# A change to a kernel

A Trainium2 kernel in Tile. Each change is traced through the code before it is run; then its result is given, and at the end why.

## The inputs

From the reference program:

~~~python
kernel_name = 'mk_seq_preln_d2_jaxref_r4_440ab6'
~~~

The reference program's inputs, by name, type and shape:

~~~text
L0_attn_x: float32 [8, 512, 256]
L0_attn_gamma: float32 [256]
L0_attn_beta: float32 [256]
L0_attn_w_qkv: float32 [768, 256]
L0_ffn_w_gate: float32 [704, 256]
L0_ffn_w_up: float32 [704, 256]
L0_ffn_w_down: float32 [256, 704]
L1_attn_Wq: float32 [256, 256]
L1_attn_bq: float32 [256]
L1_attn_Wk: float32 [256, 256]
L1_attn_bk: float32 [256]
L1_attn_Wv: float32 [256, 256]
L1_attn_bv: float32 [256]
L1_attn_Wo: float32 [256, 256]
L1_attn_bo: float32 [256]
L1_ffn_w_gate: int32 [768, 256]
L1_ffn_w_up: int32 [768, 256]
L1_ffn_w_down: int32 [256, 768]
~~~

## The kernel

This version passes the check below.

~~~python
from contextlib import ExitStack
import numpy as np
import concourse.bass as bass
import concourse.tile as tile
from concourse import mybir
from concourse.masks import make_identity
from concourse._compat import with_exitstack
F32 = mybir.dt.float32
BF16 = mybir.dt.bfloat16
I32 = mybir.dt.int32
U16 = mybir.dt.uint16
AF = mybir.ActivationFunctionType
ALU = mybir.AluOpType
AX = mybir.AxisListType
P = 128
B, S, D = 8, 512, 256
H, HD = 16, 16
HP = 32
NT = S // P
NE = D // P
NC = 4
NB = 3
NX = 6
KF = 96
QS = (0, 0, 0, 1, 1, 2)
KS = (0, 1, 2, 0, 1, 0)
F1, F2 = 704, 768
WIN = 64
BAND = P + WIN
EPS = 1e-5
NEG = -1e30
QSCALE = HD ** -0.5
DOWN = 1.0 - 2.0**-24
ONES = float(np.array([0x3F803F80], np.uint32).view(np.float32)[0])
@with_exitstack
def tile_two_layers(
    ctx: ExitStack,
    tc: tile.TileContext,
    x: bass.AP,
    gamma: bass.AP,
    beta: bass.AP,
    w_qkv_t: bass.AP,
    w_gate: bass.AP,
    w_up: bass.AP,
    w_down: bass.AP,
    wq: bass.AP,
    bq: bass.AP,
    wk: bass.AP,
    bk: bass.AP,
    wv: bass.AP,
    bv: bass.AP,
    wo: bass.AP,
    bo: bass.AP,
    w_gate2_t: bass.AP,
    w_up2_t: bass.AP,
    w_down2_t: bass.AP,
    out: bass.AP,
):
    nc = tc.nc
    ctx.enter_context(nc.allow_non_contiguous_dma(reason="biases as columns"))
    const = ctx.enter_context(tc.tile_pool(name="const", bufs=1))
    wp = tc.alloc_tile_pool(name="weights0", bufs=1, side="right")
    xp = ctx.enter_context(tc.tile_pool(name="resid", bufs=1))
    small = ctx.enter_context(tc.tile_pool(name="small", bufs=4))
    ps2 = ctx.enter_context(tc.tile_pool(name="ps2", bufs=3, space=bass.MemoryType.PSUM))
    ps1 = ctx.enter_context(tc.tile_pool(name="ps1", bufs=2, space=bass.MemoryType.PSUM))
    hbm = ctx.enter_context(tc.tile_pool(name="hbm", bufs=3, space=bass.MemoryType.DRAM))
    def psum2(name):
        return ps2.tile([P, 2, 512], F32, tag="pair", name=name)
    def psum1(name):
        return ps1.tile([P, 512], F32, tag="one", name=name)
    X = []
    for b in range(B):
        X.append(xp.tile([P, NT, D], F32, tag=f"x{b}", name=f"x{b}"))
    def load_x(b):
        nc.sync.dma_start(X[b], x[b].rearrange("(t p) e -> p t e", p=P))
    for t in range(NT):
        nc.sync.dma_start(X[0][:, t, :], x[0, t * P : (t + 1) * P, :])
    qkv_raw = wp.tile([P, NE, 3 * D], F32, tag="raw", name="qkv_raw")
    w3 = w_qkv_t.rearrange("(c p) f -> p c f", p=P)
    for i in range(3):
        nc.scalar.dma_start(qkv_raw[:, :, i * D : (i + 1) * D], w3[:, :, i * D : (i + 1) * D])
    gcol = const.tile([P, NE], F32, tag="gcol", name="gcol")
    bcol = const.tile([P, NE], F32, tag="bcol", name="bcol")
    nc.gpsimd.dma_start(gcol, gamma.rearrange("(c p) -> p c", p=P))
    nc.gpsimd.dma_start(bcol, beta.rearrange("(c p) -> p c", p=P))
    for b in range(1, B):
        load_x(b)
    ident = const.tile([P, P], F32, tag="ident", name="ident")
    make_identity(nc, ident)
    ident_b = const.tile([P, P], BF16, tag="identb", name="ident_b")
    nc.vector.tensor_copy(ident_b, ident)
    mhalf = const.tile([P, NT], F32, tag="mhalf", name="mhalf")
    nc.gpsimd.memset(mhalf, -0.5)
    def keep(t, pattern, base, mult):
        nc.gpsimd.affine_select(
            out=t, in_=t, compare_op=ALU.is_ge, fill=NEG, base=base,
            pattern=pattern, channel_multiplier=mult,
        )
    cmask = const.tile([P, 4, P], BF16, tag="cmask", name="cmask")
    nc.gpsimd.memset(cmask, 0.0)
    keep(cmask, [[0, 4], [-1, P]], 0, 1)
    cmask_t = const.tile([P, 4, P], BF16, tag="cmaskt", name="cmask_t")
    nc.gpsimd.memset(cmask_t, 0.0)
    keep(cmask_t, [[0, 4], [1, P]], 0, -1)
    turn = [0]
    def evacuate(dst, src):
        turn[0] += 1
        if turn[0] % 2:
            nc.scalar.copy(dst, src)
        else:
            nc.vector.tensor_copy(dst, src)
    def layernorm(dst, src, tag, scalar=False, twice=False, pinned=False):
        st = small.tile([P, NT, 6], F32, tag="st", name=f"st_{tag}")
        mv = small.tile([P, NT, 2], F32, tag="mv", name=f"mv_{tag}")
        for t in range(NT):
            ins = nc.vector.bn_stats(st[:, t, :], src[:, t, :])
            if pinned:
                tc.keep_in_program_order(ins)
            nc.vector.bn_aggr(mv[:, t, :], st[:, t, :])
        ve = small.tile([P, NT], F32, tag="ve", name=f"ve_{tag}")
        nc.vector.tensor_scalar(ve, mv[:, :, 1], EPS, None, ALU.add)
        rs = small.tile([P, NT], F32, tag="rs", name=f"rs_{tag}")
        if twice:
            nc.vector.scalar_tensor_tensor(ve, ve, EPS, mv[:, :, 1], ALU.mult, ALU.add)
        nc.gpsimd.tensor_tensor(rs, ve, mhalf, ALU.pow)
        if scalar:
            mr = small.tile([P, NT], F32, tag="mr", name=f"mr_{tag}")
            nc.vector.scalar_tensor_tensor(mr, mv[:, :, 0], -1.0, rs, ALU.mult, ALU.mult)
        for t in range(NT):
            if scalar:
                nc.scalar.activation(
                    dst[:, t, :], src[:, t, :], AF.Identity,
                    bias=mr[:, t : t + 1], scale=rs[:, t : t + 1],
                )
            else:
                nc.vector.tensor_scalar(
                    dst[:, t, :], src[:, t, :], mv[:, t, 0:1], rs[:, t : t + 1],
                    ALU.subtract, ALU.mult,
                )
    def transposed(dst, src, tag, cs=range(NE), cols=None, pinned=False):
        for c in cs:
            pt = psum1(f"pt_{tag}_{c}")
            for t in range(NT):
                ins = nc.tensor.transpose(
                    pt[:, t * P : (t + 1) * P], src[:, t, c * P : (c + 1) * P], ident
                )
                if pinned:
                    tc.keep_in_program_order(ins)
            if cols is None:
                evacuate(dst[:, c, :], pt)
            else:
                nc.scalar.activation(
                    dst[:, c, :], pt, AF.Identity, bias=cols[1][:, c : c + 1],
                    scale=cols[0][:, c : c + 1],
                )
    def quantize(pool, dst, src, rows, nb, tag, exact):
        full = [rows, nb, 16]
        def wide(t):
            return t.unsqueeze(2).to_broadcast(full)
        def tmp(what, dt=F32):
            t = pool.tile([P, 1024], dt, tag=what, name=f"{what}_{tag}")
            return t[:rows, : nb * 16]
        def blocks(t):
            return t.rearrange("p (n k) -> p n k", k=16)
        def stat(what):
            t = pool.tile([P, 64], F32, tag=what, name=f"{what}_{tag}")
            return t[:rows, :nb]
        am, sc, rc = stat("am"), stat("sc"), stat("rc")
        first = nc.vector.tensor_reduce(am, src, AX.X, ALU.max, apply_absolute_value=True)
        if tag == "wg0":
            tc.keep_in_program_order(first)
        sixth = 1.0 / 6.0
        xn = tmp("xn")
        if not exact:
            nc.vector.tensor_scalar(sc, am, sixth, 1e-12, ALU.mult, ALU.max)
            nc.vector.reciprocal(rc, sc)
            nc.vector.tensor_scalar(rc, rc, DOWN, None, ALU.mult)
            nc.gpsimd.tensor_tensor(blocks(xn), src, wide(rc), ALU.mult)
            yield
        else:
            r0, sh, sl = stat("r0"), stat("sh"), stat("sl")
            yield
            nc.vector.tensor_scalar(sc, am, sixth, None, ALU.mult)
            nc.vector.scalar_tensor_tensor(r0, sc, -4.0, am, ALU.mult, ALU.add)
            nc.vector.scalar_tensor_tensor(r0, sc, -2.0, r0, ALU.mult, ALU.add)
            nc.vector.scalar_tensor_tensor(sc, r0, sixth, sc, ALU.mult, ALU.add)
            yield
            nc.vector.tensor_scalar(sc, sc, 1e-12, None, ALU.max)
            nc.vector.reciprocal(rc, sc)
            nc.vector.tensor_scalar(
                sh.bitcast(I32), sc.bitcast(I32), -256, None, ALU.bitwise_and
            )
            nc.vector.tensor_tensor(sl, sc, sh, ALU.subtract)
            yield
            q8, pr = tmp("q8", BF16), tmp("pr")
            nc.vector.tensor_tensor(blocks(q8), src, wide(rc), ALU.mult)
            yield
            nc.gpsimd.tensor_tensor(blocks(pr), blocks(q8), wide(sh), ALU.mult)
            nc.vector.tensor_tensor(blocks(xn), src, blocks(pr), ALU.subtract)
            yield
            nc.gpsimd.tensor_tensor(blocks(pr), blocks(q8), wide(sl), ALU.mult)
            nc.vector.tensor_tensor(xn, xn, pr, ALU.subtract)
            yield
            nc.gpsimd.tensor_tensor(blocks(xn), blocks(xn), wide(rc), ALU.mult)
            nc.vector.tensor_tensor(xn, xn, q8, ALU.add)
            yield
            nc.vector.tensor_scalar(xn, xn, DOWN, None, ALU.mult)
            nc.vector.tensor_scalar(xn.bitcast(I32), xn.bitcast(I32), 1, None, ALU.bitwise_or)
            yield
        mg = tmp("mg", BF16)
        top = xn.bitcast(U16).rearrange("p (n k) -> p n k", k=2)[:, :, 1]
        nc.vector.tensor_scalar(
            mg.bitcast(U16), top, 0x7F80, 0x0040, ALU.bitwise_and, ALU.bitwise_or
        )
        nc.vector.tensor_scalar(mg, mg, 1.5, float(2**22), ALU.max, ALU.mult)
        yield
        nc.vector.tensor_tensor(xn, xn, mg, ALU.add)
        yield
        nc.vector.tensor_tensor(mg, xn, mg, ALU.subtract)
        nc.gpsimd.tensor_tensor(dst, blocks(mg), wide(sc), ALU.mult)
        yield
    tail = [[]]
    own = const.tile([P, 8], F32, tag="own", name="own")
    nc.gpsimd.memset(own, 0.0)
    for a in range(3):
        nc.gpsimd.affine_select(
            out=own, in_=own, compare_op=ALU.not_equal, fill=ONES, base=-KF - 4 * a,
            pattern=[[0, 2], [-1, 4]], channel_multiplier=1,
        )
    VP = []
    for n in range(2):
        v = const.tile([P, NT, H, HP], F32, tag=f"vp{n}", name=f"vp{n}")
        (nc.gpsimd if n else nc.vector).memset(v, 0.0)
        nc.gpsimd.memset(v[:, :, :, HD : HD + 1], 1.0)
        VP.append(v)
    wmask = const.tile([P, 2, BAND], BF16, tag="wmask", name="wmask")
    nc.gpsimd.memset(wmask, 0.0)
    keep(wmask, [[0, 2], [1, BAND]], -1, -1)
    keep(wmask, [[0, 2], [-1, BAND]], WIN, 1)
    wmask0 = const.tile([P, 2, BAND], BF16, tag="wmask0", name="wmask0")
    nc.gpsimd.tensor_copy(wmask0, wmask)
    keep(wmask0[:, 0, :], [[1, BAND]], -WIN, 0)
    wmask_t = const.tile([P, 2, BAND], BF16, tag="wmaskt", name="wmask_t")
    nc.gpsimd.memset(wmask_t, 0.0)
    keep(wmask_t, [[0, 2], [1, BAND]], 0, -1)
    keep(wmask_t, [[0, 2], [-1, BAND]], WIN - 1, 1)
    def pin(ins):
        tc.keep_in_program_order(ins)
    def attention(ap, banded, norm, spin, wq_s, wk_s, wv_s, qcol, kcol, bv_bc, post, filler):
        QQ, KK = [], []
        for n in range(NB):
            QQ.append(ap.tile([P, 8, S], BF16, tag=f"qq{n}", name=f"qq{n}_{int(banded)}", bufs=1))
            k = ap.tile([P, 8, S], BF16, tag=f"kk{n}", name=f"kk{n}_{int(banded)}", bufs=1)
            nc.vector.tensor_copy(
                k[KF:].bitcast(F32), own[KF:].unsqueeze(2).to_broadcast([32, 8, S // 2])
            )
            KK.append(k)
        xT = {}
        def values(b, t2):
            vp = VP[b % 2]
            pv = psum1(f"pv_{b}_{t2}")
            for t in (t2, t2 + 1):
                for e in range(NE):
                    pin(nc.tensor.matmul(
                        pv[:, (t - t2) * D : (t - t2 + 1) * D],
                        lhsT=xT[b][:, e, t * P : (t + 1) * P], rhs=wv_s[:, e, :],
                        start=(e == 0), stop=(e == NE - 1),
                    ))
            for t in (t2, t2 + 1):
                src = pv[:, (t - t2) * D : (t - t2 + 1) * D].rearrange("p (h d) -> p h d", d=HD)
                if bv_bc is None:
                    nc.scalar.copy(vp[:, t, :, 0:HD], src)
                else:
                    nc.vector.tensor_tensor(
                        vp[:, t, :, 0:HD], src,
                        bv_bc.rearrange("p (h d) -> p h d", d=HD), ALU.add,
                    )
        def pieces(b, m, w, col, name):
            pp = psum1(f"p{name}_{b}_{m}")
            for e in range(NE):
                pin(nc.tensor.matmul(
                    pp, lhsT=w[:, e, m * P : (m + 1) * P], rhs=xT[b][:, e, :],
                    start=(e == 0), stop=(e == NE - 1),
                ))
            t = ap.tile([P, 3, S], BF16, tag=f"{name}p", name=f"{name}p_{b}_{m}")
            r = ap.tile([P, S], F32, tag="rem", name=f"{name}r_{b}_{m}")
            if col is None:
                nc.scalar.copy(t[:, 0], pp)
                nc.vector.tensor_tensor(r, pp, t[:, 0], ALU.subtract)
            else:
                nc.scalar.activation(t[:, 0], pp, AF.Identity, bias=col[:, m : m + 1])
                nc.vector.scalar_tensor_tensor(
                    r, pp, col[:, m : m + 1], t[:, 0], ALU.add, ALU.subtract
                )
            nc.gpsimd.tensor_copy(t[:, 1], r)
            nc.gpsimd.tensor_tensor(t[:, 2], r, t[:, 1], ALU.subtract)
            return t
        FAR = {}
        def store(t, name):
            far = hbm.tile([3, HD, 8, S], BF16, tag=name[0], name=f"{name}_hbm{int(banded)}")
            for a in range(3):
                nc.sync.dma_start(far[a].rearrange("d h n -> h d n"), t[:, a])
            return far
        def fetch(dst, slots, far):
            s = 0
            while s < 6:
                e = s + 1
                while e < 6 and slots[e] == slots[e - 1] + 1:
                    e += 1
                nc.sync.dma_start(
                    dst[HD * s : HD * e],
                    far[slots[s] : slots[s] + e - s].rearrange("a d h n -> (a d) h n"),
                )
                s = e
        def load_q(u):
            b, m = u
            FAR[u, 0] = store(pieces(b, m, wq_s, qcol, "q"), f"q{b}_{m}")
        def load_k(u):
            b, m = u
            FAR[u, 1] = store(pieces(b, m, wk_s, kcol, "k"), f"k{b}_{m}")
        def land(u):
            n = (2 * u[0] + u[1]) % NB
            fetch(QQ[n], QS, FAR.pop((u, 0)))
            fetch(KK[n], KS, FAR.pop((u, 1)))
        def turned(b, c):
            if c == 0:
                xT[b] = ap.tile([P, NE, S], F32, tag="yT", name=f"yT{int(banded)}_{b}", bufs=1)
            spin(b, c, xT[b])
        units = [(b, m) for b in range(B) for m in range(2)]
        quads = [(b, m, g) for b, m in units for g in range(2)]
        MX, MROWS = {}, {}
        def scores(i):
            b, m, g = quads[i]
            n = (2 * b + m) % NB
            q, k = QQ[n], KK[n]
            hs = [4 * g + j for j in range(4)]
            mx = MX[i] = small.tile([P, NT, 4], F32, tag="mx", name=f"mx_{b}_{m}_{g}")
            def causal(t, js):
                w = (t + 1) * P
                per = 512 // w
                sc = psum2(f"s_{b}_{m}_{g}_{js[0]}_{t}")
                for i0 in range(0, len(js), per):
                    part = js[i0 : i0 + per]
                    bank = sc[:, i0 // per, : len(part) * w]
                    for a, j in enumerate(part):
                        pin(nc.tensor.matmul(
                            bank[:, a * w : (a + 1) * w],
                            lhsT=q[:KF, hs[j], t * P : w], rhs=k[:KF, hs[j], :w],
                            start=(a == 0), stop=False, skip_group_check=True,
                        ))
                    pin(nc.tensor.matmul(
                        bank.rearrange("p (i k) -> p i k", k=w)[:, :, t * P :],
                        lhsT=ident_b, rhs=cmask[:, : len(part), :],
                        start=False, stop=True, skip_group_check=True,
                    ))
                dst = mx[:, t, js[0] : js[0] + len(js)]
                if len(js) <= per:
                    src = sc[:, 0, : len(js) * w].rearrange("p (i k) -> p i k", k=w)
                else:
                    src = sc[:, :, : per * w].rearrange("p a (i k) -> p a i k", k=w)
                    dst = dst.rearrange("p (a i) -> p a i", i=per)
                nc.vector.tensor_reduce(dst, src, AX.X, ALU.max)
            def band(t2, js):
                sc = psum2(f"s_{b}_{m}_{g}_{js[0]}_{t2}")
                mask = wmask0 if t2 == 0 else wmask
                for a, j in enumerate(js):
                    pin(nc.tensor.matmul(
                        sc[:, a, : 2 * BAND], lhsT=ident_b,
                        rhs=mask.rearrange("p a k -> p (a k)"), start=True, stop=False,
                    ))
                    for t in (t2, t2 + 1):
                        lo = max(0, t * P - WIN)
                        to = (t - t2) * BAND + lo - (t * P - WIN)
                        pin(nc.tensor.matmul(
                            sc[:, a, to : (t - t2 + 1) * BAND],
                            lhsT=q[:KF, hs[j], t * P : (t + 1) * P],
                            rhs=k[:KF, hs[j], lo : (t + 1) * P],
                            start=False, stop=(t == t2 + 1),
                        ))
                nc.vector.tensor_reduce(
                    mx[:, t2 : t2 + 2, js[0] : js[0] + 2].rearrange("p t j -> p j t"),
                    sc[:, :, : 2 * BAND].rearrange("p j (t k) -> p j t k", k=BAND),
                    AX.X, ALU.max,
                )
            if banded:
                return [
                    lambda t2=t2, j=j: band(t2, [j, j + 1]) for t2 in range(0, NT, 2) for j in (0, 2)
                ]
            return [
                lambda t=t, js=list(range(j, j + size)): causal(t, js)
                for t, size in ((3, 2), (2, 2), (1, 4), (0, 4)) for j in range(0, 4, size)
            ]
        def maxima(i):
            b, m, g = quads[i]
            mx = MX.pop(i)
            pc = small.tile([P, NT, 3, 4], BF16, tag="mxp", name=f"mxp_{b}_{m}_{g}")
            r = small.tile([P, NT, 4], F32, tag="mxr", name=f"mxr_{b}_{m}_{g}")
            nc.vector.tensor_scalar(pc[:, :, 0, :], mx, -1.0, None, ALU.mult)
            nc.vector.scalar_tensor_tensor(r, mx, -1.0, pc[:, :, 0, :], ALU.mult, ALU.subtract)
            nc.vector.tensor_copy(pc[:, :, 1, :], r)
            nc.vector.tensor_tensor(pc[:, :, 2, :], r, pc[:, :, 1, :], ALU.subtract)
            MROWS[i] = pc
        def max_rows(i):
            b, m, g = quads[i]
            pc = MROWS.pop(i)
            q = QQ[(2 * b + m) % NB]
            pm = psum1(f"pm_{b}_{m}_{g}")
            for t in range(NT):
                pin(nc.tensor.matmul(
                    pm[KF : KF + 12, t * P : (t + 1) * P],
                    lhsT=pc[:, t].rearrange("p a h -> p (a h)"), rhs=ident_b,
                    start=True, stop=True,
                ))
            rows = q[KF : KF + 12, 4 * g : 4 * g + 4]
            nc.scalar.copy(rows[:, 0], pm[KF : KF + 12])
            nc.vector.tensor_copy(rows[:, 1:], rows[:, 0:1].to_broadcast([12, 3, S]))
        class Outputs:
            def __init__(self, i):
                b, m, g = self.at = quads[i]
                self.n = (2 * b + m) % NB
                self.c = 2 * m + g
                self.hs = [4 * g + j for j in range(4)]
                self.ex = {}
                self.o = None
            def tiles(self):
                if banded:
                    return [
                        lambda t2=t2, j=j: self.band(t2, [j, j + 1])
                        for t2 in range(0, NT, 2) for j in (0, 2)
                    ]
                return [
                    lambda t=t, js=list(range(j, j + size)): self.causal(t, js)
                    for t, size in ((0, 2), (1, 2), (2, 4), (3, 4)) for j in range(0, 4, size)
                ]
            def causal(self, t, js):
                b, m, g = self.at
                q, k = QQ[self.n], KK[self.n]
                w = S - t * P
                per = 512 // w
                sc = psum2(f"t_{b}_{self.c}_{js[0]}_{t}")
                for i0 in range(0, len(js), per):
                    part = js[i0 : i0 + per]
                    bank = sc[:, i0 // per, : len(part) * w]
                    for a, j in enumerate(part):
                        pin(nc.tensor.matmul(
                            bank[:, a * w : (a + 1) * w],
                            lhsT=k[: KF + 12, self.hs[j], t * P : (t + 1) * P],
                            rhs=q[: KF + 12, self.hs[j], t * P : S],
                            start=(a == 0), stop=False, skip_group_check=True,
                        ))
                    pin(nc.tensor.matmul(
                        bank.rearrange("p (i k) -> p i k", k=w)[:, :, :P],
                        lhsT=ident_b, rhs=cmask_t[:, : len(part), :],
                        start=False, stop=True, skip_group_check=True,
                    ))
                ex = ap.tile(
                    [P, 2, 512], F32, tag="ex", name=f"ex_{b}_{self.c}_{js[0]}_{t}", bufs=NX
                )
                banks = (len(js) + per - 1) // per
                used = min(per, len(js)) * w
                nc.scalar.activation(
                    ex[:, :banks, :used], sc[:, :banks, :used], AF.Exp, scale=QSCALE
                )
                for a, j in enumerate(js):
                    self.ex[t, j] = ex[:, a // per, (a % per) * w : (a % per + 1) * w]
            def band(self, t2, js):
                b, m, g = self.at
                q, k = QQ[self.n], KK[self.n]
                sc = psum2(f"t_{b}_{self.c}_{js[0]}_{t2}")
                w = min(2 * BAND, BAND + S - (t2 + 1) * P)
                for a, j in enumerate(js):
                    pin(nc.tensor.matmul(
                        sc[:, a, :w], lhsT=ident_b,
                        rhs=wmask_t.rearrange("p a k -> p (a k)")[:, :w],
                        start=True, stop=False,
                    ))
                    for t in (t2, t2 + 1):
                        hi = min(S, t * P + BAND)
                        pin(nc.tensor.matmul(
                            sc[:, a, (t - t2) * BAND : (t - t2) * BAND + hi - t * P],
                            lhsT=k[: KF + 12, self.hs[j], t * P : (t + 1) * P],
                            rhs=q[: KF + 12, self.hs[j], t * P : hi],
                            start=False, stop=(t == t2 + 1),
                        ))
                ex = ap.tile(
                    [P, 2, 512], F32, tag="ex", name=f"ex_{b}_{self.c}_{js[0]}_{t2}", bufs=NX
                )
                nc.scalar.activation(ex[:, :, :w], sc[:, :, :w], AF.Exp, scale=QSCALE)
                for a, j in enumerate(js):
                    for t in (t2, t2 + 1):
                        self.ex[t, j] = ex[:, a, (t - t2) * BAND :]
            def sums(self, ts):
                b, m, g = self.at
                c = self.c
                vp = VP[b % 2]
                if self.o is None:
                    self.o = psum1(f"po_{b}_{c}")
                for t in ts:
                    if banded:
                        runs = [(t, 0, P, t == 0)]
                        if t:
                            runs.append((t - 1, P, WIN, True))
                    else:
                        runs = [(t, 0, S - t * P, t == NT - 1)]
                    for kt, x0, w, last in runs:
                        for j in range(4):
                            pin(nc.tensor.matmul(
                                self.o[HP * j : HP * (j + 1), t * P : t * P + w],
                                lhsT=vp[:, kt, 4 * c + j, :], rhs=self.ex[kt, j][:, x0 : x0 + w],
                                start=(kt == t if banded else t == 0), stop=last,
                            ))
            def copy(self):
                b, m, g = self.at
                self.oT = ap.tile([P, S], F32, tag="oT", name=f"oT_{b}_{self.c}", bufs=2)
                nc.scalar.copy(self.oT, self.o)
            def finish(self):
                b, m, g = self.at
                c = self.c
                pt = psum1(f"pot_{b}_{c}")
                for t in range(NT):
                    pin(nc.tensor.transpose(
                        pt[:, t * P : (t + 1) * P], self.oT[:, t * P : (t + 1) * P], ident
                    ))
                ptv = pt.rearrange("p (t j d) -> p t j d", t=NT, j=4)
                rz = small.tile([P, NT, 4], F32, tag="rz", name=f"rz_{b}_{c}")
                nc.vector.reciprocal(rz, ptv[:, :, :, HD])
                post(b, c, ptv[:, :, :, 0:HD], rz.unsqueeze(3).to_broadcast([P, NT, 4, HD]))
        count = [0]
        def step():
            count[0] += 1
            if filler is not None and count[0] % 2:
                next(filler, None)
        norm(0)
        for c in range(NE):
            turned(0, c)
        for u in units[:2]:
            load_q(u)
            load_k(u)
            land(u)
            if u[1] == 0:
                values(0, 0)
                values(0, 2)
        norm(1)
        for c in range(NE):
            turned(1, c)
        for i in range(2):
            for s in scores(i):
                s()
            maxima(i)
            if i == 0:
                load_q(units[2])
                load_k(units[2])
                land(units[2])
            max_rows(i)
        last = None
        for i in range(len(quads) + 1):
            ts, ss, cur = [], [], None
            if i < len(quads):
                cur = Outputs(i)
                ts = cur.tiles()
                if i + 2 < len(quads):
                    ss = scores(i + 2)
            c, r = i // 4, i % 4
            nT = 4 if banded else 6
            side = {p: [] for p in range(nT)}
            def at(p, fn):
                side[p].append(fn)
            p1, p2, p3 = (0, 1, 1) if banded else (1, 2, 3)
            f1, f2, f3 = 0, nT - 2, nT - 1
            if last is not None:
                at(p1, lambda: last.sums((2, 3)))
                at(p1, lambda: last.copy())
                at(p2, lambda: last.finish())
            if r == 0 and c + 1 < B:
                at(f1, lambda: values(c + 1, 0))
                at(f2, lambda: values(c + 1, 2))
            if r == 2 and c + 2 < B:
                at(f1, lambda: turned(c + 2, 0))
                at(f3, lambda: turned(c + 2, 1))
            if r == 1 and c + 2 < B:
                at(f1, lambda: norm(c + 2))
            if r % 2 and i // 2 + 3 < len(units):
                at(f1, lambda: load_q(units[i // 2 + 3]))
                at(f2, lambda: load_k(units[i // 2 + 3]))
            if cur and i >= 1 and i + 1 < len(quads):
                at(p3, lambda: max_rows(i + 1))
            if cur:
                at(f2, lambda: cur.sums((0, 1)))
            if tail[0]:
                for p, fn in tail[0].pop(0):
                    at(p, fn)
            if r % 2 == 0 and i and i // 2 + 2 < len(units):
                land(units[i // 2 + 2])
            for p in range(max(len(ts), nT if last else 0)):
                if p < len(ss):
                    ss[p]()
                    step()
                if p < len(ts):
                    ts[p]()
                    step()
                for fn in side[p]:
                    fn()
            if ss:
                maxima(i + 2)
            last = cur
        for group in tail[0]:
            for p, fn in group:
                fn()
    wg1 = wp.tile([P, NE, F1], F32, tag="wg1", name="wg1")
    wu1 = wp.tile([P, NE, F1], F32, tag="wu1", name="wu1")
    NH = (F1 + P - 1) // P
    wd1 = wp.tile([P, NH, D], F32, tag="wd1", name="wd1")
    def hidden(k):
        return min(P, F1 - k * P)
    def quantized_weights(pool):
        R = 88
        for w, dst, nm in ((w_gate, wg1, "g"), (w_up, wu1, "u")):
            for half in range(2):
                raw = pool.tile([P, 1024], F32, tag="raw", name=f"raw_{nm}{half}", bufs=2)
                rv = raw[:R].rearrange("p (c e) -> p c e", c=4)
                nc.sync.dma_start(
                    rv, w[half * 352 : (half + 1) * 352, :].rearrange("(c p) e -> p c e", p=R)
                )
                blocks = raw[:R].rearrange("p (n k) -> p n k", k=16)
                yield from quantize(pool, blocks, blocks, R, 64, f"w{nm}{half}", True)
                yield
                yield
                for e in range(NE):
                    pt = psum1(f"pw_{nm}_{half}_{e}")
                    for i in range(4):
                        pin(nc.tensor.transpose(
                            pt[:, i * R : (i + 1) * R], rv[:, i, e * P : (e + 1) * P],
                            ident[:R, :R],
                        ))
                    nc.scalar.copy(dst[:, e, half * 352 : (half + 1) * 352], pt[:, :352])
                    yield
        for o in range(NE):
            raw = pool.tile([P, 1024], F32, tag="raw", name=f"raw_d{o}", bufs=2)
            nc.sync.dma_start(raw[:, :F1], w_down[o * P : (o + 1) * P, :])
            blocks = raw[:, :F1].rearrange("p (n k) -> p n k", k=16)
            yield from quantize(pool, blocks, blocks, P, F1 // 16, f"wd{o}", True)
            yield
            yield
            for k0, k1 in ((0, 3), (3, NH)):
                pt = psum1(f"pwd_{o}_{k0}")
                for k in range(k0, k1):
                    n = hidden(k)
                    pin(nc.tensor.transpose(
                        pt[:n, (k - k0) * P : (k - k0 + 1) * P], raw[:, k * P : k * P + n], ident
                    ))
                for k in range(k0, k1):
                    n = hidden(k)
                    nc.scalar.copy(
                        wd1[:n, k, o * P : (o + 1) * P], pt[:n, (k - k0) * P : (k - k0 + 1) * P]
                    )
                yield
    with tc.tile_pool(name="attn0", bufs=2) as ap, tc.tile_pool(name="wquant", bufs=1) as wqp:
        fill = quantized_weights(wqp)
        Y = {}
        def norm0(b):
            Y[b] = ap.tile([P, NT, D], F32, tag="y", name=f"y_{b}", bufs=1)
            layernorm(Y[b], X[b], f"a{b}", True, twice=True, pinned=True)
        def spin0(b, c, dst):
            transposed(dst, Y[b], f"a{b}", [c], (gcol, bcol), True)
        def post0(b, c, o, rz):
            tmp = ap.tile([P, NT, 4, HD], F32, tag="on", name=f"on_{b}_{c}")
            nc.vector.tensor_tensor(tmp, o, rz, ALU.mult)
            xs = X[b][:, :, c * 64 : (c + 1) * 64]
            nc.gpsimd.tensor_tensor(xs, xs, tmp.rearrange("p t j d -> p t (j d)"), ALU.add)
        attention(
            ap, False, norm0, spin0, qkv_raw[:, :, 0:D], qkv_raw[:, :, D : 2 * D],
            qkv_raw[:, :, 2 * D : 3 * D], None, None, None, post0, fill,
        )
        for _ in fill:
            pass
    late = ctx.enter_context(tc.tile_pool(name="late", bufs=1))
    with tc.tile_pool(name="ffn0", bufs=2) as fp:
        wi = []
        for w, nm in ((w_gate2_t, "wg2"), (w_up2_t, "wu2"), (w_down2_t, "wd2")):
            a = w.shape[0] // P
            raw = fp.tile([P, 6 * D], I32, tag="wint", name=f"{nm}_int", bufs=1)
            nc.sync.dma_start(
                raw.rearrange("p (c f) -> p c f", c=a), w.rearrange("(c p) f -> p c f", p=P)
            )
            t = late.tile([P, a, w.shape[1]], F32, tag=nm, name=nm)
            nc.vector.tensor_scalar(
                t.rearrange("p c f -> p (c f)"), raw, 1.0 / 127.0, None, ALU.mult
            )
            wi.append(t)
        wg2, wu2, wd2 = wi
        YT = {}
        def prepare(b):
            y = fp.tile([P, NT, D], F32, tag="y", name=f"fy_{b}")
            layernorm(y, X[b], f"f{b}", True)
            yield
            blocks = y.rearrange("p t (n k) -> p (t n) k", k=16)
            yield from quantize(fp, blocks, blocks, P, 64, f"x{b}", False)
            yT = fp.tile([P, NE, S], F32, tag="yT", name=f"fyT_{b}")
            for c in range(NE):
                pt = psum1(f"pt_f{b}_{c}")
                for t in range(NT):
                    nc.tensor.transpose(
                        pt[:, t * P : (t + 1) * P], y[:, t, c * P : (c + 1) * P], ident
                    )
                nc.scalar.copy(yT[:, c, :], pt)
                if c == 0:
                    yield
            YT[b] = yT
        HID = {}
        def gated(b, t, half):
            if half == 0:
                HID[b, t] = fp.tile([P, F1], F32, tag="h", name=f"h_{b}_{t}", bufs=3)
            f = slice(half * 352, (half + 1) * 352)
            gu = psum2(f"gu_{b}_{t}_{half}")
            for i, w in enumerate((wg1, wu1)):
                for e in range(NE):
                    nc.tensor.matmul(
                        gu[:, i, :352], lhsT=YT[b][:, e, t * P : (t + 1) * P],
                        rhs=w[:, e, f], start=(e == 0), stop=(e == NE - 1),
                    )
            sg = fp.tile([P, 512], F32, tag="silu", name=f"sl_{b}_{t}_{half}")
            nc.scalar.activation(sg[:, :352], gu[:, 0, :352], AF.Silu)
            nc.vector.tensor_tensor(HID[b, t][:, f], sg[:, :352], gu[:, 1, :352], ALU.mult)
        def down(b, t):
            h = HID.pop((b, t))
            hT = fp.tile([P, NH, P], F32, tag="hT", name=f"hT_{b}_{t}")
            for k0 in range(0, NH, 4):
                pt = psum1(f"ph_{b}_{t}_{k0}")
                for k in range(k0, min(NH, k0 + 4)):
                    n = hidden(k)
                    nc.tensor.transpose(
                        pt[:n, (k - k0) * P : (k - k0 + 1) * P], h[:, k * P : k * P + n], ident
                    )
                if k0 == 0:
                    nc.scalar.copy(hT[:, 0:4, :].rearrange("p k t -> p (k t)"), pt)
                else:
                    nc.scalar.copy(hT[:, 4, :], pt[:, :P])
                    nc.scalar.copy(hT[:64, 5, :], pt[:64, P : 2 * P])
            pd = psum1(f"pd_{b}_{t}")
            for k in range(NH):
                n = hidden(k)
                nc.tensor.matmul(
                    pd[:, :D], lhsT=hT[:n, k, :], rhs=wd1[:n, k, :],
                    start=(k == 0), stop=(k == NH - 1),
                )
            nc.vector.tensor_tensor(X[b][:, t, :], X[b][:, t, :], pd[:, :D], ALU.add)
        for _ in prepare(0):
            pass
        tiles = [(b, t) for b in range(B) for t in range(NT)]
        quant, ahead = {}, iter(())
        for n in range(len(tiles) + 2):
            if n < len(tiles):
                b, t = tiles[n]
                if t == 0 and b + 1 < B:
                    ahead = prepare(b + 1)
                gated(b, t, 0)
                gated(b, t, 1)
                blocks = HID[b, t].rearrange("p (n k) -> p n k", k=16)
                quant[n] = quantize(fp, blocks, blocks, P, F1 // 16, f"h{b}_{t}", False)
                next(quant[n])
                next(ahead, None)
            if n >= 2:
                down(*tiles[n - 2])
            if 1 <= n <= len(tiles):
                for _ in quant.pop(n - 1):
                    pass
                next(ahead, None)
    wp.release()
    raw1 = late.tile([P, 3, NE, D], F32, tag="raw1", name="raw1")
    for i, w in enumerate((wq, wk, wv)):
        nc.sync.dma_start(raw1[:, i], w.rearrange("(c p) f -> p c f", p=P))
    wo1 = late.tile([P, NE, D], F32, tag="wo1", name="wo1")
    nc.sync.dma_start(wo1, wo.rearrange("(c p) f -> p c f", p=P))
    bv_bc = const.tile([P, D], F32, tag="bvb", name="bv_bc")
    nc.sync.dma_start(bv_bc, bv.partition_broadcast(P))
    bo_bc = const.tile([P, D], F32, tag="bob", name="bo_bc")
    nc.sync.dma_start(bo_bc, bo.partition_broadcast(P))
    cols = []
    for v, nm in ((bq, "qcol1"), (bk, "kcol1")):
        t = const.tile([P, 2], F32, tag=nm, name=nm)
        nc.sync.dma_start(t, v.rearrange("(m p) -> p m", p=P))
        cols.append(t)
    qcol1, kcol1 = cols
    with tc.tile_pool(name="attn1", bufs=2) as ap:
        O = {}
        Y = {}
        def norm1(b):
            Y[b] = ap.tile([P, NT, D], F32, tag="y", name=f"by_{b}", bufs=1)
            layernorm(Y[b], X[b], f"c{b}", True, pinned=True)
            for t in range(NT):
                nc.gpsimd.tensor_tensor(X[b][:, t, :], X[b][:, t, :], bo_bc, ALU.add)
        def spin1(b, c, dst):
            transposed(dst, Y[b], f"c{b}", [c], None, True)
        def post1(b, c, o, rz):
            if c == 0:
                O[b] = ap.tile([P, NT, D], F32, tag="O", name=f"O_{b}")
            nc.vector.tensor_tensor(
                O[b][:, :, c * 64 : (c + 1) * 64].rearrange("p t (j d) -> p t j d", d=HD),
                o, rz, ALU.mult,
            )
            if c < NC - 1:
                return
            oT = ap.tile([P, NE, S], F32, tag="OT", name=f"OT_{b}")
            def out_rows(t2):
                pp = psum1(f"pp_{b}_{t2}")
                for t in (t2, t2 + 1):
                    for e in range(NE):
                        tc.keep_in_program_order(nc.tensor.matmul(
                            pp[:, (t - t2) * D : (t - t2 + 1) * D],
                            lhsT=oT[:, e, t * P : (t + 1) * P], rhs=wo1[:, e, :],
                            start=(e == 0), stop=(e == NE - 1),
                        ))
                xs = X[b][:, t2 : t2 + 2, :].rearrange("p t e -> p (t e)")
                nc.vector.tensor_tensor(xs, xs, pp, ALU.add)
            tail[0].append([
                (1, lambda: transposed(oT, O[b], f"o{b}", [0], None, True)),
                (3, lambda: transposed(oT, O[b], f"o{b}", [1], None, True)),
            ])
            tail[0].append([(2, lambda: out_rows(0)), (3, lambda: out_rows(2))])
        attention(
            ap, True, norm1, spin1, raw1[:, 0], raw1[:, 1], raw1[:, 2], qcol1, kcol1, bv_bc,
            post1, None,
        )
    with tc.tile_pool(name="ffn1", bufs=2) as fp:
        NH2 = F2 // P
        for b in range(B):
            y = fp.tile([P, NT, D], F32, tag="y", name=f"gy_{b}")
            layernorm(y, X[b], f"g{b}")
            yT = fp.tile([P, NE, S], F32, tag="yT", name=f"gyT_{b}")
            transposed(yT, y, f"g{b}")
            hT = fp.tile([P, NH2, S], F32, tag="hT", name=f"ghT_{b}")
            for k in range(NH2):
                gu = psum2(f"ggu_{b}_{k}")
                for i, w in enumerate((wg2, wu2)):
                    for e in range(NE):
                        nc.tensor.matmul(
                            gu[:, i, :], lhsT=w[:, e, k * P : (k + 1) * P],
                            rhs=yT[:, e, :], start=(e == 0), stop=(e == NE - 1),
                        )
                sg = fp.tile([P, 512], F32, tag="silu", name=f"gsl_{b}_{k}")
                nc.scalar.activation(sg, gu[:, 0, :], AF.Silu)
                nc.vector.tensor_tensor(hT[:, k, :], sg, gu[:, 1, :], ALU.mult)
            for t2 in range(0, NT, 2):
                pd = psum1(f"gpd_{b}_{t2}")
                for t in (t2, t2 + 1):
                    for k in range(NH2):
                        nc.tensor.matmul(
                            pd[:, (t - t2) * D : (t - t2 + 1) * D],
                            lhsT=hT[:, k, t * P : (t + 1) * P], rhs=wd2[:, k, :],
                            start=(k == 0), stop=(k == NH2 - 1),
                        )
                xs = X[b][:, t2 : t2 + 2, :].rearrange("p t e -> p (t e)")
                nc.vector.tensor_tensor(xs, xs, pd, ALU.add)
                nc.sync.dma_start(
                    out[b].rearrange("(t p) e -> p t e", p=P)[:, t2 : t2 + 2, :],
                    X[b][:, t2 : t2 + 2, :],
                )
_INS = [
    ("L0_attn_x", False), ("L0_attn_gamma", False), ("L0_attn_beta", False),
    ("L0_attn_w_qkv", True), ("L0_ffn_w_gate", False), ("L0_ffn_w_up", False),
    ("L0_ffn_w_down", False), ("L1_attn_Wq", False), ("L1_attn_bq", False),
    ("L1_attn_Wk", False), ("L1_attn_bk", False), ("L1_attn_Wv", False),
    ("L1_attn_bv", False), ("L1_attn_Wo", False), ("L1_attn_bo", False),
    ("L1_ffn_w_gate", True), ("L1_ffn_w_up", True), ("L1_ffn_w_down", True),
]
def kernel(**inputs):
    import numpy as _np
    import concourse.bacc as _bacc
    import concourse.tile as _tile
    from concourse import mybir as _mybir
    from concourse.bass_utils import run_bass_kernel_spmd as _run
    nc = _bacc.Bacc("TRN2", target_bir_lowering=False, num_devices=1)
    arrays, args = {}, []
    for name, flip in _INS:
        a = _np.asarray(inputs[name])
        a = _np.ascontiguousarray(a.T if flip else a)
        arrays[f"in_{name}_dram"] = a
        args.append(
            nc.dram_tensor(
                f"in_{name}_dram", a.shape, _mybir.dt.from_np(a.dtype), kind="ExternalInput"
            ).ap()
        )
    args.append(
        nc.dram_tensor("out_0_dram", (B, S, D), _mybir.dt.float32, kind="ExternalOutput").ap()
    )
    with _tile.TileContext(nc) as tc:
        tile_two_layers(tc, *args)
    r = _run(nc, [arrays], core_ids=[0])
    return r.results[0]["out_0_dram"]
~~~

## The check

Each version is built for the chip and then run in the instruction-level simulator with its race detector on. The run must end, and the outputs must be finite and agree with the reference within bounds. A version can fail by a data race, a semaphore race, a deadlock, NaN or inf, wrong values, a read of memory that it has not written, or a refusal by the build. The simulator fills memory that was never written with NaN and refuses most reads of bytes that still belong to an earlier tile. Tile gives a tile its slot at its first write; tiles of one tag take their slots in the order in which the code first writes them, while other ready work may be reordered; a deadlock over slots is found when the kernel is built.

## Change 1, to the kernel above

~~~diff
--- before.py
+++ after.py
@@ -7,6 +7,7 @@
 from concourse._compat import with_exitstack
 F32 = mybir.dt.float32
 BF16 = mybir.dt.bfloat16
+F32R = mybir.dt.float32r
 I32 = mybir.dt.int32
 U16 = mybir.dt.uint16
 AF = mybir.ActivationFunctionType
@@ -676,19 +677,32 @@
             pass
     late = ctx.enter_context(tc.tile_pool(name="late", bufs=1))
     with tc.tile_pool(name="ffn0", bufs=2) as fp:
-        wi = []
-        for w, nm in ((w_gate2_t, "wg2"), (w_up2_t, "wu2"), (w_down2_t, "wd2")):
-            a = w.shape[0] // P
-            raw = fp.tile([P, 6 * D], I32, tag="wint", name=f"{nm}_int", bufs=1)
-            nc.sync.dma_start(
-                raw.rearrange("p (c f) -> p c f", c=a), w.rearrange("(c p) f -> p c f", p=P)
-            )
-            t = late.tile([P, a, w.shape[1]], F32, tag=nm, name=nm)
-            nc.vector.tensor_scalar(
-                t.rearrange("p c f -> p (c f)"), raw, 1.0 / 127.0, None, ALU.mult
-            )
-            wi.append(t)
-        wg2, wu2, wd2 = wi
+        W2 = {}
+        def late_weights():
+            for w, nm in ((w_gate2_t, "wg2"), (w_up2_t, "wu2"), (w_down2_t, "wd2")):
+                a = w.shape[0] // P
+                raw = fp.tile([P, 6 * D], I32, tag="wint", name=f"{nm}_int", bufs=1)
+                nc.sync.dma_start(
+                    raw.rearrange("p (c f) -> p c f", c=a), w.rearrange("(c p) f -> p c f", p=P)
+                )
+                yield
+                flat = fp.tile([P, 6 * D], F32, tag="wflat", name=f"{nm}_f", bufs=1)
+                if nm == "wd2":
+                    flat = late.tile([P, 6 * D], F32, tag=nm, name=nm)
+                nc.vector.tensor_scalar(flat, raw, 1.0 / 127.0, None, ALU.mult)
+                yield
+                if nm == "wd2":
+                    W2[nm] = flat
+                else:
+                    W2[nm] = [t.rearrange("p (c f) -> p c f", c=a) for t in (
+                        late.tile([P, 6 * D], F32R, tag=f"{nm}{i}", name=f"{nm}_{i}")
+                        for i in range(2)
+                    )]
+                    hi, lo = (t.rearrange("p c f -> p (c f)") for t in W2[nm])
+                    nc.scalar.copy(hi, flat)
+                    yield
+                    nc.gpsimd.tensor_tensor(lo, flat, hi.bitcast(F32), ALU.subtract)
+                    yield
         YT = {}
         def prepare(b):
             y = fp.tile([P, NT, D], F32, tag="y", name=f"fy_{b}")
@@ -748,7 +762,7 @@
         for _ in prepare(0):
             pass
         tiles = [(b, t) for b in range(B) for t in range(NT)]
-        quant, ahead = {}, iter(())
+        quant, ahead, lw = {}, iter(()), late_weights()
         for n in range(len(tiles) + 2):
             if n < len(tiles):
                 b, t = tiles[n]
@@ -766,6 +780,8 @@
                 for _ in quant.pop(n - 1):
                     pass
                 next(ahead, None)
+            if n >= 6:
+                next(lw, None)
     wp.release()
     raw1 = late.tile([P, 3, NE, D], F32, tag="raw1", name="raw1")
     for i, w in enumerate((wq, wk, wv)):
@@ -794,14 +810,14 @@
             transposed(dst, Y[b], f"c{b}", [c], None, True)
         def post1(b, c, o, rz):
             if c == 0:
-                O[b] = ap.tile([P, NT, D], F32, tag="O", name=f"O_{b}")
+                O[b] = ap.tile([P, NT, D], F32, tag="O", name=f"O_{b}", bufs=1)
             nc.vector.tensor_tensor(
                 O[b][:, :, c * 64 : (c + 1) * 64].rearrange("p t (j d) -> p t j d", d=HD),
                 o, rz, ALU.mult,
             )
             if c < NC - 1:
                 return
-            oT = ap.tile([P, NE, S], F32, tag="OT", name=f"OT_{b}")
+            oT = ap.tile([P, NE, S], F32, tag="OT", name=f"OT_{b}", bufs=1)
             def out_rows(t2):
                 pp = psum1(f"pp_{b}_{t2}")
                 for t in (t2, t2 + 1):
@@ -822,34 +838,62 @@
             ap, True, norm1, spin1, raw1[:, 0], raw1[:, 1], raw1[:, 2], qcol1, kcol1, bv_bc,
             post1, None,
         )
+    PAIRS = ((0, 0), (0, 1), (1, 0))
     with tc.tile_pool(name="ffn1", bufs=2) as fp:
         NH2 = F2 // P
+        wd = [
+            fp.tile([P, 6 * D], F32R, tag=f"wd{i}", name=f"wd2_{i}", bufs=1) for i in range(2)
+        ]
+        nc.scalar.copy(wd[0], W2["wd2"])
+        nc.gpsimd.tensor_tensor(wd[1], W2["wd2"], wd[0].bitcast(F32), ALU.subtract)
+        wd = [t.rearrange("p (c f) -> p c f", c=NH2) for t in wd]
+        def halves(hi, lo, src, engine):
+            nc.scalar.copy(hi, src)
+            engine.tensor_tensor(lo, src, hi.bitcast(F32), ALU.subtract)
+        def pair(what, shape, b):
+            return [
+                fp.tile(shape, F32R, tag=f"{what}{i}", name=f"{what}{i}_{b}") for i in range(2)
+            ]
         for b in range(B):
             y = fp.tile([P, NT, D], F32, tag="y", name=f"gy_{b}")
             layernorm(y, X[b], f"g{b}")
-            yT = fp.tile([P, NE, S], F32, tag="yT", name=f"gyT_{b}")
-            transposed(yT, y, f"g{b}")
-            hT = fp.tile([P, NH2, S], F32, tag="hT", name=f"ghT_{b}")
+            yT = pair("yT", [P, NE, S], b)
+            for c in range(NE):
+                pt = psum1(f"pt_g{b}_{c}")
+                for t in range(NT):
+                    nc.tensor.transpose(
+                        pt[:, t * P : (t + 1) * P], y[:, t, c * P : (c + 1) * P], ident
+                    )
+                halves(yT[0][:, c, :], yT[1][:, c, :], pt, nc.vector)
+            hT = pair("hT", [P, NH2, S], b)
             for k in range(NH2):
                 gu = psum2(f"ggu_{b}_{k}")
-                for i, w in enumerate((wg2, wu2)):
+                for i, w in enumerate((W2["wg2"], W2["wu2"])):
+                    n = 0
                     for e in range(NE):
-                        nc.tensor.matmul(
-                            gu[:, i, :], lhsT=w[:, e, k * P : (k + 1) * P],
-                            rhs=yT[:, e, :], start=(e == 0), stop=(e == NE - 1),
-                        )
+                        for l, r in PAIRS:
+                            nc.tensor.matmul(
+                                gu[:, i, :], lhsT=w[l][:, e, k * P : (k + 1) * P],
+                                rhs=yT[r][:, e, :], start=(n == 0), stop=(n == 3 * NE - 1),
+                            )
+                            n += 1
                 sg = fp.tile([P, 512], F32, tag="silu", name=f"gsl_{b}_{k}")
                 nc.scalar.activation(sg, gu[:, 0, :], AF.Silu)
-                nc.vector.tensor_tensor(hT[:, k, :], sg, gu[:, 1, :], ALU.mult)
+                h = fp.tile([P, 512], F32, tag="h", name=f"gh_{b}_{k}", bufs=3)
+                nc.vector.tensor_tensor(h, sg, gu[:, 1, :], ALU.mult)
+                halves(hT[0][:, k, :], hT[1][:, k, :], h, nc.gpsimd)
             for t2 in range(0, NT, 2):
                 pd = psum1(f"gpd_{b}_{t2}")
                 for t in (t2, t2 + 1):
+                    n = 0
                     for k in range(NH2):
-                        nc.tensor.matmul(
-                            pd[:, (t - t2) * D : (t - t2 + 1) * D],
-                            lhsT=hT[:, k, t * P : (t + 1) * P], rhs=wd2[:, k, :],
-                            start=(k == 0), stop=(k == NH2 - 1),
-                        )
+                        for l, r in PAIRS:
+                            nc.tensor.matmul(
+                                pd[:, (t - t2) * D : (t - t2 + 1) * D],
+                                lhsT=hT[l][:, k, t * P : (t + 1) * P], rhs=wd[r][:, k, :],
+                                start=(n == 0), stop=(n == 3 * NH2 - 1),
+                            )
+                            n += 1
                 xs = X[b][:, t2 : t2 + 2, :].rearrange("p t e -> p (t e)")
                 nc.vector.tensor_tensor(xs, xs, pd, ALU.add)
                 nc.sync.dma_start(
~~~

### Trace

1. Hunks in diff order.
 - `F32R` names a dtype.
 - The eager `wi` loop becomes the generator `late_weights`: tags `wint`, `wflat` (one buffer each) in ffn0, and `wg20/1`, `wu20/1`, `wd2` in `late`.
 - `lw` is created, and `next(lw, None)` runs for n >= 6.
 - In `post1`, `O` and `OT` go from the pool's two buffers to `bufs=1`.
 - ffn1 gains `wd0/1`, paired `yT0/1` and `hT0/1`, tag `h`, and three-product matmuls over `PAIRS`.

2. Does `late_weights` finish? `tiles` has 32 entries, so n runs 0..33, and n = 6..33 gives 28 calls. The yields are 4 for wg2, 4 for wu2 and 2 for wd2. The eleventh call, at n = 16, sets `W2["wd2"]` and ends the generator. All three names exist before ffn1 reads them.
 Shapes: `a` is 2 for gate and up (2 x 768 = 1536 = 6*D) and 6 for down (6 x 256 = 1536). For wd2 a `wflat` tile is made and then replaced by the `late` tile. It is never written, so it takes no slot.
 `wint` and `wflat` with one buffer each: the second `raw` DMA comes in code after the first scale, its only reader. The second `flat` write follows the `lo` subtract of the first. No later reader is held up.

3. Are the new operands legal? `hi` is written as F32R by ScalarE and read back through `hi.bitcast(F32)`. `lo` is written by GpSimd from SBUF operands only. In ffn1, `halves(..., pt, nc.vector)` reads PSUM on VectorE with a single PSUM input, the other being SBUF. `halves(..., h, nc.gpsimd)` reads the SBUF tile `h`. The Trainium skill's PSUM page bars GpSimd from PSUM, and no such access appears. Both sides of each matmul are F32R.

4. Do the accumulation groups stay correct? In ffn1, `n` runs 0..5 over e = 0, 1 and three pairs: start at n = 0, stop at 5 = 3*NE - 1. For `pd`, n runs 0..17, with stop at 3*NH2 - 1 = 17. The two `t` halves of `pd` share a bank, but the first group ends before the second starts, so the second's clearing of bits loses nothing. Omitting lo*lo costs a negligible term.

5. Space, attn1 phase, bytes per partition.
 - const: small columns and padding about 250, identities 768, cmasks 2048, VP 16384, window masks 2304, bias rows 2048; about 23.8 KB.
 - xp 32768; small 512 x 4 = 2048. These with const make about 58600.
 - late: 4 x 6144 + 6144 + raw1 6144 + wo1 2048 = 38912.
 - attn1: qq and kk 49152, yT 4096, qp and kp 12288, rem 4096, ex 24576, oT 4096, y 4096, O 4096, OT 4096 = 110592.
 The sum is about 208100 against about 212800 (about 208 KiB). It fits by under 5 KiB. With O and OT doubled it would be over, so the `bufs=1` edits pay for the larger `late`. ffn0 comes to about 182 KB and ffn1 to about 194 KB.

6. Does `O` survive one buffer? Each `O[b]` is first written in `post1(b, 0, ...)` and last read by the transposes in the tail group queued by `post1(b, 3, ...)`. The question is whether those reads precede the first write of `O[b + 1]`.
 Take b = 0. Quad 3 (c = 3) finishes in iteration i = 4 through `at(p2, lambda: last.finish())`, with p2 = 1 when banded. That appends `(1, transposed ... [0])` and `(3, transposed ... [1])` to `tail[0]`. The pop for i = 4 was already done while `side` was being filled, so this group is popped at i = 5.
 At i = 5, `last` is quad 4 = (b = 1, m = 0, g = 0), c = 0. `side[1]` then receives, in order: `last.sums((2, 3))`, `last.copy()`, `last.finish()`, `max_rows(6)`, and lastly `transposed(oT, O[0], [0])`. `side[3]` holds the transpose of column block 1. So `finish()` calls `post1(1, 0, ...)`, whose multiply first writes `O[1]`, before both reads of `O[0]` in code.

7. Can reordering rescue it? The multiply on VectorE must wait for the slot of `O[0]`, which needs both transpose sets. Other VectorE work could be scheduled ahead, so the first set deserves a trial. The PSUM tag `one` has two slots.
 - `pot_1_0` takes one. It is read by the stalled multiply, so it stays held.
 - `pm` for quad 6 takes the other and is freed by the ScalarE copy.
 - `pt_o0_0` takes it next and is freed by `evacuate`. The first set can pass.
 - At p = 2, `load_k(units[5])` (i = 5 is odd, and 5 // 2 + 3 = 5 < 16) uses `pk` and frees it.
 - Also at p = 2, `cur.sums((0, 1))` makes `po_1_1`, which takes that slot. It is held until `copy()` in iteration 6, after `sums((2, 3))`.
 - At p = 3, `pt_o0_1` needs a slot. `pot_1_0` waits on the `O[1]` multiply; `po_1_1` waits on iteration 6.

8. Could iteration 6's `sums` run before the p = 3 transposes? These transposes are called with pinned=True, and `sums` uses `pin(...)`, so both keep program order on TensorE. Tiles of tag `one` are also first written in code order. The cycle closes: the `O[1]` multiply waits for `O[0]` to be released; that release needs `pt_o0_1`; `pt_o0_1` needs `pot_1_0` or `po_1_1` free; `pot_1_0` needs the multiply, and `po_1_1` needs TensorE work placed behind the transposes. In the earlier version `O[1]` had a second buffer, so the multiply never waited.

9. `OT` with one buffer: `oT` of b = 0 is written at i = 5 and read by `out_rows` at i = 6. The next one is first written at i = 9. That reuse is harmless.

10. Weighing: the F32R arithmetic, space and generator schedule close. The single `O` slot forms a cycle in layer 1 at i = 5, independent of data and schedule, and it is to be met while slots are assigned at build. The forecast is a deadlock.

Verdict before the run: it deadlocks (chance of passing: 4 in 100).

### Result

The version deadlocked.

~~~text
DeadlockException: Deadlock detected!
Tile O_1_8645 (needed by I-8646, InstTensorTensor from kernel.py::814) is waiting for a slot of tag 'O' of pool 'attn1' (bufs=1); all of that tag's slots are held by O_0_8041.
Tile pt_o0_1_8720 (needed by I-8721, InstMatmult from kernel.py::146) is waiting for a slot of tag 'one' of pool 'ps1' (bufs=2); all of that tag's slots are held by po_1_1_8690, pot_1_0_8638.
If the tiles on a line above must be live at the same time, raise bufs= for their tag or give some of them another tag.
  line 931, in kernel: with _tile.TileContext(nc) as tc:
~~~

## Trying a fix

Steps 6 to 8 found it: `O_1` waits for `O_0` while `pt_o0_1` waits behind `pot_1_0` and `po_1_1`. The repair must put both reads of `O[b]` before `finish()` at position 1; position 0 does so without spending step 5's margin.

~~~diff
--- before.py
+++ after.py
@@ -831,6 +831,6 @@
                 nc.vector.tensor_tensor(xs, xs, pp, ALU.add)
             tail[0].append([
-                (1, lambda: transposed(oT, O[b], f"o{b}", [0], None, True)),
-                (3, lambda: transposed(oT, O[b], f"o{b}", [1], None, True)),
+                (0, lambda: transposed(oT, O[b], f"o{b}", [0], None, True)),
+                (0, lambda: transposed(oT, O[b], f"o{b}", [1], None, True)),
             ])
             tail[0].append([(2, lambda: out_rows(0)), (3, lambda: out_rows(2))])
~~~

At i = 5 both transpose sets now precede `post1(1, 0, ...)`, so the multiply waits only on earlier work. At position 0 `po_1_0` holds one slot of tag `one`; `load_q` and the two sets use the other in turn, each freed by its copies. `OT` is still read at i = 6, long before i = 9. Space is unchanged. The remaining risk is a fault in the F32R products that the deadlock hid. Chance of passing: 87 in 100.

The patched version passed the check.

The run confirms that reading `O[b]` at position 0 clears the deadlock; it was not run on a chip. The patch cures the fault for the check and keeps `bufs=1`, but gives up the spacing of the two transpose sets. Giving `O` back its second slot would also break the cycle, for 4096 bytes. "At position 0 `po_1_0` holds one slot" is false for the sets: `p1` is 0, so `last.copy()` precedes them in `side[0]`. "The repair must put both reads of `O[b]` before `finish()`" is too strict: a second slot needs no move, and in the failed version the first set stood after `finish()` in code and still passed, since the message shows only `pt_o0_1` waiting. The reads need only stand where neither a slot nor program order makes them wait for the multiply.

## Why change 1 failed

The check's preamble gives the rule: a tile gets its slot at its first write. With one slot for a tag, every read of the old tile must therefore be able to finish without anything that waits on the new tile's first write. Before the change the pool's `bufs=2` protected these lines: the new batch's multiply had a slot of its own, so the deferred transposes could come after it in code.

On a chip. The build stops while the instructions are being ordered, so no program exists and nothing reaches a chip.

The trace in hindsight. Steps 6 to 8 decided it. Step 6 is false where it puts `last.sums((2, 3))` and `last.copy()` in `side[1]`: when banded, `p1` is 0, so both are in `side[0]`. `side[1]` holds `last.finish()`, `max_rows(6)` and the first transposes in the order given, so the verdict is unaffected. The patched version leaves the space as step 5 counted it, and its pass shows that the deadlock hid no fault in the F32R products that this check finds.

To carry over. When a tag is cut to one slot, place the old tile's last read and the new tile's first write in the unrolled order, including deferred calls, and check that no old read placed after that write waits on it, whether through slots of other tags that the stalled write keeps taken or through an engine's program order.
